# A change to a kernel

A Trainium2 kernel in raw Bass. Each change is traced through the code before it is run; then its result is given, and at the end why.

## The kernel

This version passes the check below. Parts that the changes do not touch are left out, as marked.

~~~python
import concourse.bass as bass
from concourse import mybir
from contextlib import ExitStack
P = 128
class Steps:
    def __init__(self, engine, sem):
        self.engine, self.sem, self.value, self.offset = engine, sem, 0, 0
    def mark(self, instruction):
        self.value += 1
        instruction.then_inc(self.sem, 1)
    def wait(self):
        self.engine.wait_ge(self.sem, self.value + self.offset)
    def wait_but_last(self):
        self.engine.wait_ge(self.sem, self.value + self.offset - 1)
    def done(self, instruction):
        self.mark(instruction)
        self.wait()
    def enter(self, index, per_turn):
        self.begun, self.per_turn, self.offset = self.value, per_turn, index * per_turn
    def leave(self, turns):
        assert self.value == self.begun + self.per_turn, self.value - self.begun
        self.value, self.offset = self.begun + turns * self.per_turn, 0
def gnn_moe_kernel(nc, x, src, dst, edge_weight, W, bias, W_gat, att_src, att_dst, b_gat,
                   ln_gamma, ln_beta, W1, b1, W2, b2, edge_index, out):
    F32, I32, F16, BF16 = mybir.dt.float32, mybir.dt.int32, mybir.dt.float16, mybir.dt.bfloat16
    ALU, ACT, AX = mybir.AluOpType, mybir.ActivationFunctionType, mybir.AxisListType.X
    ds = bass.ds
    N, D = x.shape
    KD = D // P
    NT = -(-N // P)
    N_LAST = N - (NT - 1) * P
    NP_ = NT * P
    E1 = src.shape[0]
    HALF = 13
    G = 2 * HALF
    NG = -(-E1 // (P * G))
    C1 = NG * G
    E1_LAST = E1 - (P - 1) * C1
    U = 8
    K1 = -(-((P * C1 + (P - 1) * NT) // P) // U) * U
    L = -(-(P * G + 2 * (P - 1) * NT) // P // 2) * 2
    EX, _, HID = W1.shape
    KH = HID // P
    HEADS = att_src.shape[0]
    CH = HEADS * EX
    ROW = CH + 2 * HEADS
    E2 = edge_index.shape[1]
    C2E = E2 // P
    C2 = NT + C2E
    U2 = 12
    T2 = -(-C2 // U2)
    C2T = T2 * U2
    CG = -(-C2T // NG)
    SUB = 4
    SUBS = U2 // SUB
    LOOPS = -(-NT // U2)
    COUNT_TURNS = 3
    RANK_0 = COUNT_TURNS
    PLACE_TURN = RANK_0 + T2
    MOVE_0 = PLACE_TURN + 1
    MARK_0 = MOVE_0 + T2
    SLOTS = 6
    C2G = -(-C2 // SLOTS) * SLOTS
    NS = CH + HEADS
# ... lines 65 to 68 left out
    LN_EPS = 1e-5
    BIG = 1e30
    MIDDLE = float(NP_ // 2)
    NO_CHUNK = 4096.0
    GROUPS4 = -(-NT // 4)
    BLK = 512
    TB = BLK // P
    NBLK = NT // TB
    assert NT == NBLK * TB + 1 and NP_ // 2 <= 2048
    ctx = ExitStack()
    with ctx:
        def sb(name, shape, dt=F32):
            return ctx.enter_context(nc.sbuf_tensor(name, shape, dt))
        def sem(name):
            return ctx.enter_context(nc.semaphore(name))
        h_dram = nc.dram_tensor("h_rows", [NP_, D], F32, kind="Internal").ap()
        gat_dram = nc.dram_tensor("gat_rows", [NP_, ROW], F32, kind="Internal").ap()
        sums_dram = nc.dram_tensor("gat_sums", [P * C2, NS], F32, kind="Internal").ap()
        rows_dram = nc.dram_tensor("gat_key_rows", [C2T, 2, P], F16, kind="Internal").ap()
        y_dram = nc.dram_tensor("expert_rows", [NP_, EX, D], F32, kind="Internal").ap()
        xs = sb("xs", [P, NT, D])
        big_t = sb("big_t", [P, KD * NP_])
        big_w = sb("big_w", [P, 2 * EX * KD * HID])
        big_h = sb("big_h", [P, 2 * KH * BLK])
        big_g = sb("big_g", [P, max(C2G * ROW, (C2T + 1) * NT)])
        big_y = sb("big_y", [P, 2 * TB * D])
        REGION = max(4 * K1 + 9 * C1, (4 * HEADS + 3) * C2)
        region = sb("region", [P, REGION])
        def part(place, start, shape, dt=F32):
            n = 1
            for s in shape:
                n *= s
            words = n if dt in (F32, I32) else -(-n // 2)
            assert start + words <= place.shape[1], (place.shape, start, shape)
            v = place[:, start:start + words]
            if dt is not F32:
                v = v.bitcast(dt)
            if len(shape) == 2:
                v = v.rearrange("p (a b) -> p a b", b=shape[1])
            elif len(shape) == 3:
                v = v.rearrange("p (a b c) -> p a b c", b=shape[1], c=shape[2])
            return v, start + words
        xT, _ = part(big_t, 0, [KD, NP_])
        ind5, n_ = part(big_t, 0, [T5, C1])
        at5, n_ = part(big_t, n_, [T5, C1])
        in5, n_ = part(big_t, n_, [T5, C1])
        rows2, n_ = part(big_t, 0, [2, U2, 2 * P], F16)
        rows2 = rows2.rearrange("p s u (v e) -> p s u v e", v=2)
        olT0, n_ = part(big_t, n_, [U2, P])
        rsel, n_ = part(big_t, n_, [U2, NT])
        same, n_ = part(big_t, n_, [U2, P], F16)
        ocol, n_ = part(big_t, 0, [U2, C2], F16)
        olane2, n_ = part(big_t, n_, [U2, P], F16)
        oval2, n_ = part(big_t, n_, [U2, P], F16)
        V20, _ = part(big_t, 0, [NS, C2])
        W1_sb, n_ = part(big_w, 0, [KD, EX, HID])
        W2_sb, _ = part(big_w, n_, [EX, KH, D])
        cum1, _ = part(big_w, 0, [NT, C1], F16)
        OH, n_ = part(big_w, 0, [C2T, NT], BF16)
        CT, n_ = part(big_w, n_, [C2T, NT], BF16)
        TK = C2T // 3
        key_rows, _ = part(big_w, n_, [3, 2 * P], F16)
        key_rows = key_rows.rearrange("p b (v e) -> p b v e", v=2)[0:TK, :, :, :]
        VS, _ = part(big_w, 0, [C2, NS])
        h_ff, _ = part(big_h, 0, [2, KH, BLK])
        olane1, _ = part(big_h, 0, [2, HALF, P])
        GT, _ = part(big_g, 0, [C2G, ROW])
        ochunk, n_ = part(big_g, 0, [2, HALF, L])
        pay_oh, n_ = part(big_g, n_, [2, HALF, 2 * L])
        PT, _ = part(big_g, 0, [C2T + 1, NT])
# ... lines 139 to 142 left out
        idx_s, n_ = part(region, 0, [K1], I32)
        w_s, n_ = part(region, n_, [K1])
        loc_s, n_ = part(region, n_, [K1])
        pack_i, n_ = part(region, n_, [K1], I32)
        n_sorting = n_
        lane1, n_ = part(region, n_, [C1])
        chunk1, n_ = part(region, n_, [C1])
        payload, n_ = part(region, n_, [2, C1])
        n_ranked = n_
        src1, n_ = part(region, n_, [C1], I32)
        dst1, n_ = part(region, n_, [C1], I32)
        tile1, n_ = part(region, n_, [C1])
        place1, n_ = part(region, n_, [C1])
        tmp1, n_ = part(region, n_, [C1], I32)
        ol1, n_ = part(region, n_ranked, [CG, P], BF16)
        lo2, n_ = part(region, n_, [C2T])
        hi2, n_ = part(region, n_, [C2T])
        val2, n_ = part(region, n_, [C2T + LOOPS * U2])
        pos2, n_ = part(region, n_sorting, [C2T])
        lane2, n_ = part(region, n_, [C2T + LOOPS * U2])
        col2, n_ = part(region, n_, [C2T + LOOPS * U2])
        tmp2, n_ = part(region, n_, [C2T])
        tmp2i, n_ = part(region, n_, [C2T], I32)
        ad_e, n_ = part(region, 0, [HEADS, C2])
        e_e, n_ = part(region, n_, [HEADS, C2])
        f_e, n_ = part(region, n_, [HEADS, C2])
        s_e, n_ = part(region, n_, [HEADS, C2])
        keep, n_ = part(region, n_, [C2])
        drop_f, n_ = part(region, n_, [C2])
        drop_r, n_ = part(region, n_, [C2])
        ident = sb("ident", [P, P])
# ... lines 174 to 195 left out
        keyc2 = sb("keyc2", [P, C2T])
# ... lines 197 to 208 left out
        msgs, n_ = part(big_m, 0, [U, D])
# ... lines 210 to 213 left out
        key2 = sb("key2", [P, C2], I32)
        src2 = sb("src2", [P, C2], I32)
# ... lines 216 to 223 left out
        key_tile, _ = part(starts, 0, [C2], I32)
        node_sums, n_ = part(big_m, 0, [NT, NS])
        agg, n_ = part(big_m, n_, [NT, CH])
        agg2, n_ = part(big_m, n_, [NT, CH])
        sc4 = sb("sc4", [P, EX, NT])
        gate = sb("gate", [P, EX, NT])
        rank4 = sb("rank4", [P, EX, NT])
        pair = bucket
        gT, n_ = part(big_g, 0, [NT, P])
        gT = gT[0:EX, :, :]
        diag, n_ = part(big_g, n_, [4, P])
        y_in = [part(big_h, i * EX * D, [EX, D])[0] for i in range(4)] + [part(big_w, C2 * NS + i * EX * D, [EX, D])[0] for i in range(2)]
        YS = len(y_in)
        bank = [ctx.enter_context(nc.psum_tensor(f"bank{i}", [P, 512], F32)) for i in range(8)]
        AGG = 4
        def agg_bank(u):
            return bank[(0, 1, 4, 5)[u % AGG]][:, 0:D]
        names = """ld_src ld_dst ld_wt ld_x ld_w ld_keys ld_ffw pads_set consts dve_step pool_step
            counts_ready counts_mm ends_ready ends_mm geq_ready geq_mm
# ... lines 243 to 254 left out
        S = {n: sem(n) for n in names}
# ... lines 256 to 264 left out
        def _(sp):
            sp.wait_ge(S["pads_set"], 1)
            for place, array, landed in ((src1, src, "ld_src"), (dst1, dst, "ld_dst"),
                                         (payload[:, 0, :], edge_weight, "ld_wt")):
                sp.dma_start(place[0:P - 1, :], array[0:(P - 1) * C1].rearrange("(p c) -> p c", c=C1)).then_inc(S[landed], 16)
                sp.dma_start(place[P - 1:P, 0:E1_LAST], array[(P - 1) * C1:E1].rearrange("(p c) -> p c", p=1)).then_inc(S[landed], 16)
            sp.dma_start(xs[:, 0:NT - 1, :], x[0:(NT - 1) * P, :].rearrange("(t p) d -> p t d", p=P)).then_inc(S["ld_x"], 16)
            sp.dma_start(xs[0:N_LAST, NT - 1, :], x[(NT - 1) * P:N, :]).then_inc(S["ld_x"], 16)
# ... lines 273 to 293 left out
            def load_rows(k, side):
                sp.dma_start(rows2[:, side, :, :, :], rows_dram[ds(k * U2, U2), :, :].unsqueeze(0).to_broadcast([P, U2, 2, P])
                             ).then_inc(rows_landed[side], 16)
# ... lines 297 to 309 left out
            def store_y(tile0, tiles, e, nth):
                sp.wait_ge(S["y_ready"], nth)
                sp.dma_start(y_dram[ds(tile0 * P, tiles * P), e, :].rearrange("(t p) d -> p t d", p=P),
                             y_sb[:, e % 2, 0:tiles, :]).then_inc(y_stored[e % 2], 16)
# ... lines 314 to 317 left out
                store_y(NBLK * TB, 1, e, NBLK * EX + e + 1)
            for s in range(2):
                sp.wait_ge(y_stored[s], 16 * (EX // 2) * (NBLK + 1))
            sp.wait_ge(S["down_mm"], 2 * TB + EX * (NBLK * TB + 1))
            def load_y(t):
                sp.dma_start(y_in[t % YS], y_dram[t * P:(t + 1) * P, :, :]).then_inc(y_loaded[t % YS], 16)
            for t in range(YS):
                load_y(t)
            sp.wait_ge(S["sums_ready"], 1)
            sp.dma_start(sums_dram.rearrange("(p c) s -> p (c s)", p=P), VS.rearrange("p c s -> p (c s)")).then_inc(S["sums_sent"], 16)
            for t in range(NT):
                sp.wait_ge(S["out_ready"], t + 1)
                rows = P if t < NT - 1 else N_LAST
                sp.dma_start(out[t * P:t * P + rows, :], xs[0:rows, t, :]).then_inc(S["out_sent"], 16)
                if t + YS < NT:
                    load_y(t + YS)
            sp.wait_ge(S["out_sent"], 16 * NT)
        @block.gpsimd
        def _(pool):
            steps = Steps(pool, S["pool_step"])
            steps.mark(pool.memset(xs[:, NT - 1, :], 0.0))
            for v in (src1, dst1, payload[:, 0, :]):
                steps.mark(pool.memset(v, 0))
            steps.wait()
            pool.nop().then_inc(S["pads_set"], 1)
            steps.mark(pool.memset(ident[:, :], 0.0))
# ... lines 344 to 348 left out
            for v, pattern, cm in ((iota16[:, :], [[1, 512]], 0), (iota_k[:, :], [[1, K1]], 0), (iota_p[:, :], [[0, 1]], 1)):
                steps.mark(pool.iota(v, pattern=pattern, base=0, channel_multiplier=cm, allow_small_or_imprecise_dtypes=True))
            steps.wait()
            steps.mark(pool.memset(first_g[:, :, 0:1], 0.0))
            steps.mark(pool.affine_select(out=ident[:, :], in_=ident[:, :], compare_op=ALU.not_equal, fill=1.0, base=0,
# ... lines 354 to 357 left out
            steps.mark(pool.iota(src2[:, 0:NT], pattern=[[P, NT]], base=0, channel_multiplier=1))
            steps.wait()
            steps.done(pool.memset(tri16[:, :], 1.0))
            steps.done(pool.affine_select(out=tri16[:, :], in_=tri16[:, :], compare_op=ALU.is_gt, fill=0.0, base=0,
# ... lines 362 to 368 left out
            with pool.Fori(0, NT // T5) as i:
                for u in range(T5):
                    pool.wait_ge(S["in_ready"], 1 + i * T5 + (u + 1))
                    pool.wait_ge(S["place_added"], T5 + i * T5 + u)
                    pool.nop(nofuse=True)
                    pool.tensor_tensor(place1, place1, in5[:, u, :], ALU.add).then_inc(S["place_added"], 1)
            pool.wait_ge(S["ranks_done"], 1)
            pool.wait_ge(S["ld_keys"], 32)
            steps.mark(pool.memset(lo2, -1.0))
            steps.mark(pool.memset(hi2, -1.0))
            steps.mark(pool.memset(val2, 0.0))
            steps.wait()
            steps.mark(pool.tensor_copy(lo2[:, 0:C2], key2[:, :]))
            steps.mark(pool.memset(keyc2[:, :], 0.0))
            steps.mark(pool.tensor_copy(hi2[:, 0:C2], key_tile))
            steps.mark(pool.tensor_scalar(val2[:, 0:C2], src2[:, :], MIDDLE, None, ALU.subtract))
            steps.wait()
            steps.done(pool.tensor_scalar(keyc2[:, 0:C2], hi2[:, 0:C2], float(P), MIDDLE, ALU.mult, ALU.subtract))
            steps.mark(pool.tensor_tensor(keyc2[:, 0:C2], keyc2[:, 0:C2], lo2[:, 0:C2], ALU.add))
            steps.mark(pool.memset(val2[:, C2T:C2T + NT], 1.0))
            steps.wait()
            pool.nop().then_inc(S["keys_ready"], 1)
            with pool.Fori(0, NG) as g:
                pool.wait_ge(S["hots_used"], g * 2 + 1)
                steps.enter(g, 1)
                steps.done(pool.tensor_copy(lane_now[:, :], lane1[:, ds(g * G, HALF)]))
                steps.leave(NG)
                pool.nop(nofuse=True)
                for c in range(HALF):
                    last = pool.tensor_scalar(olane1[:, 0, c, :], iota_k[:, 0:P], lane_now[:, c:c + 1], None, ALU.is_equal)
                last.then_inc(S["lane_hots_ready"], 1)
            pool.wait_ge(S["edges_ready"], 1)
            for u in range(T5):
                pool.wait_ge(h_sent[u], 16 * (NT // T5))
            def gather_turn(turn, side, slots, rows, numbers, table, free, copied, landed):
                pool.tensor_copy(idx_turn[:, side, 0:slots], numbers[:, ds(turn * slots, slots)]).then_inc(copied, 1)
                pool.wait_ge(copied, turn + 1)
                for u in range(slots):
                    pool.wait_ge(free, turn * slots + (u + 1))
                    pool.nop(nofuse=True)
                    pool.indirect_dma_start(rows[:, u, :], None, table,
                                            bass.IndirectOffsetOnAxis(ap=idx_turn[:, side, u:u + 1], axis=0)).then_inc(landed[u], 16)
            def gather_all(turns, *how):
                with pool.Fori(0, turns // 2) as i:
                    gather_turn(i * 2, 0, *how)
                    gather_turn(i * 2 + 1, 1, *how)
                for turn in range(turns // 2 * 2, turns):
                    gather_turn(turn, 0, *how)
# ... lines 417 to 420 left out
            gather_all(C2G // SLOTS, SLOTS, gat_slot, src_sorted, gat_dram, S["gat_free"], S["gat_idx_copied"], gat_in)
            pool.wait_ge(S["sums_sent"], 16)
            for t in range(NT):
                pool.indirect_dma_start(node_sums[:, t, :], None, sums_dram,
                                        bass.IndirectOffsetOnAxis(ap=endpos[:, t:t + 1], axis=0)).then_inc(sums_in, 16)
        def ln_act(act, which):
            out_rows = (lambda i, u: h_out[:, u, :]) if which == "a" else (lambda i, u: GT[:, ds(i * T5 + u, 1), 0:CH])
            def copy(i, u):
                act.wait_ge(S[f"xn_T_{which}"], T5 + i * T5 + (u + 1))
                act.wait_ge(S[f"proj_mm_{which}"], i * T5 + (u + 1))
                if which == "b":
                    act.wait_ge(S["xT_done"], i * T5 + (u + 1))
                view = bank[u][:, 0:D].rearrange("p (k n) -> p k n", k=KD)
                nc.scalar.activation(xnT[:, u, :, :], view, ACT.Copy).then_inc(S[f"xnT_copied_{which}"], 1)
            def take(i, u, first):
                act.wait_ge(S[f"proj_mm_{which}"], T5 + i * T5 + (u + 1))
                if which == "a" and not first:
                    act.wait_ge(h_sent[u], i * 16)
                width = D if which == "a" else CH
                nc.scalar.activation(out_rows(i, u), bank[5 + u % 3][:, 0:width], ACT.Copy).then_inc(S[f"proj_taken_{which}"], 1)
            def turn(i, first=False):
                for u in range(T5 + 1):
                    if u < T5:
                        copy(i, u)
                    if u:
                        take(i, u - 1, first)
# ... lines 447 to 450 left out
        def _(act):
# ... lines 452 to 461 left out
            nc.scalar.activation(rstd[:, 1, :], rstd[:, 0, :], ACT.Sqrt).then_inc(S["std_a"], 1)
            ln_act(act, "a")
            for n in range(6):
                act.wait_ge(S["keys_T"], n + 1)
                nc.scalar.activation(key_rows[:, n // 2, n % 2, :], bank[n][0:TK, 0:P], ACT.Copy).then_inc(S["keys_T_copied"], 1)
            act.wait_ge(S["keys_ready"], 1)
            def group_leaves(g, side):
                act.wait_ge(S["hots_used"], g * 2 + 4)
                act.wait_ge(S["group_T_mm"], g + 1)
                nc.scalar.activation(group_sb[:, :, :], bank[3 + side][:, 0:2 * L].rearrange("p (v l) -> p v l", v=2),
                                     ACT.Copy).then_inc(S["group_copied"], 1)
            def counts_leave(g):
                act.wait_ge(S["cnt_mm"], g + 2)
                nc.scalar.activation(CT[:, ds(g * CG, CG), :], bank[0][:, 0:CG * NT].rearrange("p (u t) -> p u t", u=CG),
                                     ACT.Copy).then_inc(S["cnt_copied"], 1)
            def group_T_leaves(g):
                act.wait_ge(S["group_T_mm"], g + 2)
                act.wait_ge(S["moved_mm"], g + 2)
                nc.scalar.activation(group_T[:, :, :], bank[5][0:L, 0:2 * P].rearrange("p (v l) -> p v l", v=2),
                                     ACT.Copy).then_inc(S["group_T_copied"], 1)
            def squares(g):
                for u in range(CG):
                    last = nc.scalar.activation(ol1[:, u, :], iota16[:, 0:P], ACT.Square, scale=-1.0, bias=lo2[:, ds(g * CG + u, 1)])
                last.then_inc(S["squares_ready"], 1)
            def sort_turn(g, side, first=False):
                if not first:
                    group_leaves(g - 1, 1 - side)
                    counts_leave(g - 1)
                squares(g)
                if not first:
                    group_T_leaves(g - 1)
                act.wait_ge(S["squares_ready"], g + 1)
                nc.scalar.activation(ol1, ol1, ACT.Relu, scale=-2.0, bias=ones[:, 0:1]).then_inc(S["ol_ready"], 1)
            sort_turn(0, 0, True)
            sort_turn(1, 1)
# ... lines 497 to 502 left out
            def row_hots(i, side, first):
                k = i * 2 + side
                act.wait_ge(rows_landed[side], i * 16 + 16)
                if not first:
                    act.wait_ge(S["r_mm"], k - 1)
                nc.scalar.activation(olT[side], rows2[:, side, :, 0, :], ACT.Square, scale=-1.0, bias=iota_p[:, 0:1]).then_inc(S["olT_squares"], 1)
                act.wait_ge(S["olT_squares"], k + 1)
                nc.scalar.activation(olT[side], olT[side], ACT.Relu, scale=-2.0, bias=ones[:, 0:1]).then_inc(S["olT_ready"], 1)
# ... lines 511 to 534 left out
            def hidden(tokens, e, up_before, down_before):
                act.wait_ge(S["down_mm"], 2 * TB + down_before)
                for j in range(KH):
                    act.wait_ge(S["up_mm"], up_before + (j + 1))
                    nc.scalar.activation(h_ff[:, e % 2, j, 0:tokens], bank[j][:, 0:tokens], ACT.Gelu,
                                         bias=b1_sb[:, e, j:j + 1]).then_inc(S["up_free"], 1)
            def rows(tiles, e, down_before, stored_before):
                if stored_before is not None:
                    act.wait_ge(y_stored[e % 2], stored_before)
                for t in range(tiles):
                    act.wait_ge(S["down_mm"], 2 * TB + down_before + (t + 1))
                    nc.scalar.activation(y_sb[:, e % 2, t, :], bank[4 + t][:, 0:D], ACT.Copy).then_inc(S["down_taken"], 1)
                act.wait_ge(S["down_taken"], TB + down_before + tiles)
                act.nop().then_inc(S["y_ready"], 1)
            def block_act(i, first):
                for e in range(EX + 1):
                    if e < EX:
                        hidden(BLK, e, (i * EX + e) * KH, (i * EX + (e - 1)) * TB)
                    if e:
                        stored = None if first and e - 1 < 2 else (i * (EX // 2) + (e - 1) // 2) * 16
                        rows(TB, e - 1, (i * EX + (e - 1)) * TB, stored)
# ... lines 556 to 569 left out
            act.wait_ge(S["wexp_in"], 1)
            nc.scalar.activation(gate[:, :, :], gate[:, :, :], ACT.Exp).then_inc(S["wexp_out"], 1)
            act.wait_ge(S["gate_ready"], 1)
            for j in range(GROUPS4):
                tiles = min(4, NT - j * 4)
                act.wait_ge(S["gate_T"], j + 1)
                nc.scalar.activation(gT[:, 4 * j:4 * j + tiles, :],
                                     bank[2 + j % 2][0:EX, 0:tiles * P].rearrange("p (t n) -> p t n", n=P), ACT.Copy).then_inc(S["gate_T_copied"], 1)
                for t in range(4 * j, 4 * j + tiles):
                    if t >= 4:
                        act.wait_ge(S["gb_mm"], t - 3)
                    nc.scalar.activation(diag[:, t % 4, :], ident[:, :], ACT.Copy, scale=gate[:, EX - 1, t:t + 1]).then_inc(S["diag_ready"], 1)
        def ln_pe(pe, which):
            rhs = w_sb if which == "a" else wgat_sb
            width = D if which == "a" else CH
            def transpose(i, u):
                pe.wait_ge(S[f"xn_ready_{which}"], i * T5 + (u + 1))
                pe.wait_ge(S[f"xnT_copied_{which}"], i * T5 + (u + 1))
                for k in range(KD):
                    last = nc.tensor.transpose(bank[u][:, k * P:(k + 1) * P], xn[:, u, k * P:(k + 1) * P], ident[:, :])
                last.then_inc(S[f"xn_T_{which}"], 1)
            def project(i, u):
                pe.wait_ge(S[f"xnT_copied_{which}"], T5 + i * T5 + (u + 1))
                pe.wait_ge(S[f"proj_taken_{which}"], i * T5 + (u + 1))
                for k in range(KD):
                    last = nc.tensor.matmul(bank[5 + u % 3][:, 0:width], xnT[:, u, k, :], rhs[:, k, :],
                                            start=(k == 0), stop=(k == KD - 1))
                last.then_inc(S[f"proj_mm_{which}"], 1)
            with pe.Fori(0, NT // T5) as i:
                for u in range(T5 + 1):
                    if u < T5:
                        transpose(i, u)
                    if u:
                        project(i, u - 1)
            pe.wait_ge(S[f"proj_taken_{which}"], 2 + NT)
        @block.tensor
        def _(pe):
# ... lines 607 to 634 left out
            def sum_half(g, side, half):
                if half == 0:
                    pe.wait_ge(S["group_copied"], g + 1)
                    pe.wait_ge(S["lane_hots_ready"], g + 1)
                pe.wait_ge(S["hots_ready"], g * 2 + (half + 1))
                for c in range(HALF):
                    last = nc.tensor.matmul(bank[3 + side][:, 0:2 * L], olane1[:, half, c, :], pay_oh[:, half, c, :],
                                            start=(half == 0 and c == 0), stop=(half == 1 and c == HALF - 1))
                last.then_inc(S["hots_used"], 1)
            def transpose_group(g):
                pe.wait_ge(S["group_copied"], g + 3)
                for v in range(2):
                    last = nc.tensor.transpose(bank[5][0:L, v * P:(v + 1) * P], group_sb[:, v, :], ident[:, :])
                last.then_inc(S["group_T_mm"], 1)
            def move_group(g, side):
                pe.wait_ge(S["group_T_copied"], g + 1)
                pe.wait_ge(S["ogc_ready"], g + 1)
                for v in range(2):
                    last = nc.tensor.matmul(bank[6 + v][:, 0:K1], group_T[:, v, :], ogc[:, side, :], start=False, stop=False)
                last.then_inc(S["moved_mm"], 1)
# ... lines 655 to 678 left out
            def sum_chunk(turn, u):
                pe.wait_ge(S["onehot_ready"], turn * U + (u + 1))
                pe.wait_ge(S["agg_free"], turn * U + (u + 1))
                pe.wait_ge(gathered[u], turn * 16 + 16)
                nc.tensor.matmul(agg_bank(u), S1[:, u, :], msgs[:, u, :], start=True, stop=True).then_inc(S["slots_free"], 1)
            def move(k, q, into):
                pe.wait_ge(S["perm_scaled"], k * SUBS + (q + 2))
                pe.wait_ge(S["perm_ready"], k * SUBS + (q + 1))
                for u in range(q * SUB, (q + 1) * SUB):
                    last = nc.tensor.matmul(into[:, 0:C2], oval2[:, u, :], ocol[:, u, :], start=False, stop=False)
                last.then_inc(S["perm_used"], 1)
# ... lines 690 to 699 left out
            def rank_turn(i, side):
                k = i * 2 + side
                for u in range(U):
                    sum_chunk(k + RANK_0, u)
                    if u == 0:
                        pe.wait_ge(S["olT_ready"], k + 1)
                        pe.wait_ge(S["r_used"], k + 1)
                        for c in range(U2):
                            last = nc.tensor.matmul(bank[6 + side][:, c * NT:(c + 1) * NT], olT[side][:, c, :],
                                                    PT[:, ds(k * U2 + c, 1), :].rearrange("p a t -> p (a t)"), start=True, stop=True)
                        last.then_inc(S["r_mm"], 1)
# ... lines 711 to 717 left out
            def move_turn(k, into):
                for u in range(U):
                    sum_chunk(k + MOVE_0, u)
                    if u in (3, 5, 7):
                        move(k, (u - 3) // 2, into)
# ... lines 723 to 732 left out
            def up(tokens, e, off, up_before):
                for j in range(KH):
                    pe.wait_ge(S["up_free"], up_before + (j + 1))
                    for k in range(KD):
                        last = nc.tensor.matmul(bank[j][:, 0:tokens], W1_sb[:, k, e, j * P:(j + 1) * P],
                                                xT[:, k, ds(off, tokens)], start=(k == 0), stop=(k == KD - 1))
                    last.then_inc(S["up_mm"], 1)
            def down(tiles, e, up_before, taken):
                pe.wait_ge(S["up_free"], up_before + 2 * KH)
                for t in range(tiles):
                    pe.wait_ge(S["down_taken"], taken + t)
                    for j in range(KH):
                        last = nc.tensor.matmul(bank[4 + t][:, 0:D], h_ff[:, e % 2, j, t * P:(t + 1) * P], W2_sb[:, e, j, :],
                                                start=(j == 0), stop=(j == KH - 1))
                    last.then_inc(S["down_mm"], 1)
# ... lines 748 to 756 left out
            def exchange(q):
                k, shift = exchanges[q]
                pe.wait_ge(S["cols_ready"], q + 1)
                nc.tensor.transpose(bank[6][0:k, 0:P], edge_cols[:, 0, 0:k], ident[:, :])
                nc.tensor.transpose(bank[6][0:k, P:2 * P], edge_cols[:, 1, 0:k], ident[:, :]).then_inc(S["cols_T"], 1)
                pe.wait_ge(S["across_ready"], q + 1)
                nc.tensor.transpose(bank[7][:, 0:k], across[0:k, 2, shift:shift + P], ident[0:k, 0:k]).then_inc(S["across_T"], 1)
            pe.wait_ge(S["down_taken"], TB + NBLK * EX * TB)
            exchange(0)
# ... lines 766 to 777 left out
            for j in range(GROUPS4 + 1):
# ... lines 779 to 787 left out
                for t in range(4 * j - 4, min(4 * j, NT)):
                    if t >= 4:
                        pe.wait_ge(S["gb_used"], t - 3)
                    rows = bank[(0, 1, 4, 5)[t % 4]][:, 0:D]
                    nc.tensor.matmul(rows, gT[:, t, :], b2_sb[:, :], start=True, stop=False)
                    pe.wait_ge(S["diag_ready"], t + 1)
                    pe.wait_ge(y_loaded[t % YS], 16 * (t // YS + 1))
                    nc.tensor.matmul(rows, diag[:, t % 4, :], y_in[t % YS][:, EX - 1, :], start=False, stop=True).then_inc(S["gb_mm"], 1)
        @block.vector
        def _(dve):
            steps = Steps(dve, S["dve_step"])
            V = nc.vector
            dve.nop().then_inc(S["agg_free"], AGG)
            dve.nop().then_inc(S["r_used"], 2)
            dve.nop().then_inc(S["gat_free"], SLOTS)
            dve.nop().then_inc(S["xT_done"], T5)
            dve.nop().then_inc(S["in_ready"], 1)
            dve.wait_ge(S["consts"], 1)
            dve.wait_ge(S["ld_src"], 32)
# ... lines 807 to 814 left out
            def statistics(which):
                with dve.Fori(0, NT // T5) as i:
                    steps.enter(i, T5)
                    for u in range(T5):
                        t = ds(i * T5 + u, 1)
                        steps.mark(V.bn_stats(stats[:, t, :].rearrange("p a s -> p (a s)"), xs[:, t, :].rearrange("p a d -> p (a d)")))
                    steps.leave(NT // T5)
                steps.wait()
                for t in range(NT):
                    steps.mark(V.bn_aggr(mv[:, t, :], stats[:, t, :]))
                steps.wait()
                inverse_deviation(rstd, mv[:, :, 1], which)
            def apply_turn(i, which, keep_before):
                for u in range(T5):
                    t = ds(i * T5 + u, 1)
                    if keep_before:
                        keep_transposed(i - 1, u)
                    dve.wait_ge(S[f"xn_T_{which}"], i * T5 + (u + 1))
                    V.tensor_scalar(xn[:, u, :], xs[:, t, :].rearrange("p a d -> p (a d)"),
                                    mv[:, t, 0:1].rearrange("p a s -> p (a s)"), rstd[:, 3, t],
                                    ALU.subtract, ALU.mult).then_inc(S[f"xn_ready_{which}"], 1)
            def keep_transposed(i, u):
                dve.wait_ge(S["xnT_copied_b"], T5 + i * T5 + (u + 1))
                V.tensor_copy(xT[:, :, ds((i * T5 + u) * P, P)], xnT[:, u, :, :]).then_inc(S["xT_done"], 1)
            def inverse_deviation(r, variance, which):
                steps.done(V.tensor_scalar(r[:, 0, :], variance, LN_EPS, None, ALU.add))
                dve.nop().then_inc(S[f"var_{which}"], 1)
                dve.wait_ge(S[f"std_{which}"], 1)
                steps.done(V.reciprocal(r[:, 2, :], r[:, 1, :]))
                steps.done(V.tensor_tensor(r[:, 3, :], r[:, 2, :], r[:, 2, :], ALU.mult))
                steps.done(V.tensor_tensor(r[:, 3, :], r[:, 3, :], r[:, 0, :], ALU.mult))
                steps.done(V.tensor_scalar(r[:, 3, :], r[:, 3, :], -0.5, 1.5, ALU.mult, ALU.add))
                steps.done(V.tensor_tensor(r[:, 3, :], r[:, 3, :], r[:, 2, :], ALU.mult))
            dve.wait_ge(S["ld_x"], 32)
            statistics("a")
            with dve.Fori(0, NT // T5) as i:
                steps.enter(i, 2 * T5)
                for u in range(T5):
                    steps.mark(V.tensor_scalar(ind5[:, u, :], tile1, iota_k[:, ds(i * T5 + u, 1)], None, ALU.is_equal))
                apply_turn(i, "a", False)
                steps.wait()
                for u in range(T5):
                    steps.mark(V.tensor_tensor_scan(cum1[:, ds(i * T5 + u, 1), :].rearrange("p a c -> p (a c)"),
                                                    ones[:, 0:1].to_broadcast([P, C1]), ind5[:, u, :], 0.0, ALU.mult, ALU.add))
                steps.wait()
                steps.leave(NT // T5)
            ends = cum1.rearrange("p b (g c) -> p b g c", c=G)[:, :, :, G - 1]
# ... lines 862 to 866 left out
            steps.mark(V.tensor_copy(flat[5], bank[1][:, 0:NT * NG]))
            steps.wait()
            steps.done(V.tensor_tensor_scan(flat[1], first_g[:, :, :].rearrange("p b g -> p (b g)"), flat[5],
                                            0.0, ALU.mult, ALU.add))
# ... lines 871 to 889 left out
            for g in range(NG):
                steps.mark(V.tensor_tensor_scan(by_g[1][:, g, :], ones[:, 0:NT], by_g[0][:, g, :], 0.0, ALU.mult, ALU.add))
            steps.wait()
            steps.done(V.tensor_tensor(by_g[0][:, :, :], by_g[1][:, :, :], by_g[0][:, :, :], ALU.subtract))
            steps.done(V.tensor_tensor(cnt[4][:, :, :], by_g[0][:, :, :].rearrange("p g b -> p b g"), cnt[3][:, :, :], ALU.subtract))
# ... lines 895 to 909 left out
            steps.done(V.tensor_copy(end_col[:, :], bank[2][0:NT, 0:1]))
            V.tensor_scalar(geq, iota_k[0:NT, :], end_col[:, 0:1], None, ALU.is_ge).then_inc(S["geq_ready"], 1)
            dve.wait_ge(S["geq_mm"], 1)
            steps.done(V.tensor_scalar(tile_of_chunk[:, :], bank[3][0:1, 0:K1], float(NT - 1), None, ALU.min))
            with dve.Fori(0, NT // T5) as i:
                steps.enter(i, T5)
                dve.wait_ge(S["in_ready"], i * T5 + 1)
                for u in range(T5):
                    b = ds(i * T5 + u, 1)
                    steps.mark(V.tensor_tensor(at5[:, u, :].rearrange("p (g c) -> p g c", c=G),
                                               cum1[:, b, :].rearrange("p a (g c) -> p (a g) c", c=G),
                                               cnt[5][:, b, :].rearrange("p a g -> p (a g)").unsqueeze(2).to_broadcast([P, NG, G]),
                                               ALU.add))
                steps.wait()
                for u in range(T5):
                    dve.wait_ge(S["place_added"], i * T5 + (u + 1))
                    V.scalar_tensor_tensor(in5[:, u, :], tile1, iota_k[:, ds(i * T5 + u, 1)], at5[:, u, :],
                                           ALU.is_equal, ALU.mult).then_inc(S["in_ready"], 1)
                steps.leave(NT // T5)
            dve.wait_ge(S["place_added"], T5 + NT)
            steps.done(V.tensor_copy(tmp1, place1))
            steps.done(V.tensor_single_scalar(src1, tmp1, P - 1, ALU.bitwise_and))
            steps.mark(V.tensor_copy(lane1, src1))
            steps.done(V.tensor_single_scalar(tmp1, tmp1, 7, ALU.logical_shift_right))
            steps.mark(V.tensor_copy(chunk1, tmp1))
            dve.wait_ge(S["ld_keys"], 32)
            steps.done(V.tensor_single_scalar(key_tile, key2[:, :], 7, ALU.logical_shift_right))
            steps.done(V.tensor_single_scalar(key2[:, :], key2[:, :], P - 1, ALU.bitwise_and))
            dve.nop().then_inc(S["ranks_done"], 1)
            def hots_turn(g, side):
                for half in range(2):
                    dve.wait_ge(S["hots_used"], g * 2 + (half + 1))
                    col = ds(g * G + half * HALF, HALF)
                    bc = lambda v, n: v.unsqueeze(2).to_broadcast([P, HALF, n])
                    steps.mark(V.tensor_tensor(ochunk[:, half, :, :], iota16[:, 0:L].unsqueeze(1).to_broadcast([P, HALF, L]),
                                               bc(chunk1[:, col], L), ALU.is_equal))
                    if half:
                        V.tensor_tensor(olane1[:, half, :, :], iota16[:, 0:P].unsqueeze(1).to_broadcast([P, HALF, P]),
                                        bc(lane1[:, col], P), ALU.is_equal)
                    steps.wait()
                    view = pay_oh[:, half, :, :].rearrange("p c (v l) -> p c v l", v=2)
                    for v in range(2):
                        last = V.tensor_tensor(view[:, :, v, :], ochunk[:, half, :, :], bc(payload[:, v, col], L), ALU.mult)
                    last.then_inc(S["hots_ready"], 1)
                dve.wait_ge(S["moved_mm"], g + 1)
                V.tensor_scalar(ogc[:, side, :], iota_k[0:L, :], global_chunk[0:L, 2, ds(g, 1)], None,
                                ALU.is_equal).then_inc(S["ogc_ready"], 1)
                V.tensor_tensor(OH[:, ds(g * CG, CG), :], iota16[:, 0:NT].unsqueeze(1).to_broadcast([P, CG, NT]),
                                hi2[:, ds(g * CG, CG)].unsqueeze(2).to_broadcast([P, CG, NT]), ALU.is_equal).then_inc(S["tile_hots_ready"], 1)
            dve.wait_ge(S["keys_ready"], 1)
            with dve.Fori(0, NG // 2) as i:
                steps.enter(i, 4)
                for side in range(2):
                    hots_turn(i * 2 + side, side)
                steps.leave(NG // 2)
            dve.wait_ge(S["moved_all"], 1)
# ... lines 966 to 971 left out
            def dest_hots(turn, u):
                c = ds(turn * U + u, 1)
                V.tensor_scalar(S1[:, u, :], iota_k[:, 0:P], loc_s[:, c], w_s[:, c], ALU.is_equal, ALU.mult).then_inc(S["onehot_ready"], 1)
            def tiles_of(turn):
                return nc.values_load_multi_w_load_instructions(
                    tile_of_chunk[0:1, ds(turn * U, U)], engines=[mybir.EngineType.DVE], min_val=0, max_val=NT - 1,
                    skip_runtime_bounds_check_because="a count of buckets, of which the smaller of it and NT - 1 was taken")[1]
            def sum_chunk(turn, tiles, u, last=False):
                dve.wait_ge(S["slots_free"], U + turn * U + (u + 1))
                dve.wait_ge(S["agg_free"], AGG + turn * U + u)
                acc = xs[:, ds(tiles[u], 1), :].rearrange("p a d -> p (a d)")
                V.tensor_tensor(acc, acc, agg_bank(u), ALU.add).then_inc(S["agg_free"], 1)
                if not last:
                    dest_hots(turn + 1, u)
# ... lines 986 to 1057 left out
            def move_hots(k, q):
                dve.wait_ge(S["perm_used"], k * SUBS + (q + 1))
                for u in range(q * SUB, (q + 1) * SUB):
                    last = V.tensor_scalar(ocol[:, u, :], iota16[:, 0:C2], col2[:, ds(k * U2 + u, 1)], None, ALU.is_equal)
                last.then_inc(S["perm_ready"], 1)
            def move_turn(k, last=False):
                tiles = tiles_of(k + MOVE_0)
                for u in range(U):
                    sum_chunk(k + MOVE_0, tiles, u, last)
                    if u in (0, 2, 4):
                        move_hots(k, u // 2)
# ... lines 1069 to 1124 left out
            def spread(initial):
                for h in range(HEADS):
                    steps.mark(V.tensor_tensor_scan(ad_e[:, h, :], keep, s_e[:, h, :], initial(h), ALU.mult, ALU.add))
                steps.wait()
# ... lines 1129 to 1134 left out
            def scan_max(o, flags, initial, reverse):
                for h in range(HEADS):
                    a, b, c = o[:, h, :], flags, e_e[:, h, :]
                    if reverse:
                        a, b, c = a[:, ::-1], b[:, ::-1], c[:, ::-1]
                    steps.mark(V.tensor_tensor_scan(a, b, c, initial(h), ALU.add, ALU.max))
                steps.wait()
# ... lines 1142 to 1159 left out
            def scan_sums(initial):
                for s in range(NS):
                    steps.mark(V.tensor_tensor_scan(VS[:, :, s], keep, V20[:, s, :], initial(s), ALU.mult, ALU.add))
                steps.wait()
# ... lines 1164 to 1174 left out
            def row(i):
                return gam_b[:, i, :].unsqueeze(1).to_broadcast([P, NT, CH])
            def node(v):
                return v.unsqueeze(2).to_broadcast([P, NT, CH])
# ... lines 1179 to 1194 left out
            for a in range(EX):
                for b in range(a + 1, EX):
                    steps.done(V.tensor_tensor(pair[:, 0, :], sc4[:, a, :], sc4[:, b, :], ALU.is_ge))
                    steps.mark(V.tensor_tensor(rank4[:, b, :], rank4[:, b, :], pair[:, 0, :], ALU.add))
                    steps.mark(V.scalar_tensor_tensor(rank4[:, a, :], rank4[:, a, :], 1.0, pair[:, 0, :], ALU.add, ALU.subtract))
                    steps.wait()
            flat_r = rank4[:, :, :].rearrange("p e t -> p (e t)")
            steps.done(V.tensor_scalar(flat_r, flat_r, 2.0, None, ALU.is_lt))
# ... lines 1203 to 1209 left out
            steps.done(V.tensor_tensor(gate[:, :, :], gate[:, :, :], pair[:, 3, :].unsqueeze(1).to_broadcast([P, EX, NT]), ALU.mult))
            dve.nop().then_inc(S["gate_ready"], 1)
            for t0 in range(0, NT, 2):
                pair_ = range(t0, min(t0 + 2, NT))
                for t in pair_:
                    dve.wait_ge(y_loaded[t % YS], 16 * (t // YS + 1))
                for e in range(EX - 1):
                    for t in pair_:
                        steps.mark(V.scalar_tensor_tensor(xs[:, t, :], y_in[t % YS][:, e, :], gate[:, e, t:t + 1], xs[:, t, :],
                                                          ALU.mult, ALU.add))
                        if len(pair_) == 2:
                            steps.wait_but_last()
                        else:
                            steps.wait()
                for t in pair_:
                    dve.wait_ge(S["gb_mm"], t + 1)
                    if t == t0 + 1:
                        steps.wait()
                    V.tensor_tensor(xs[:, t, :], xs[:, t, :], bank[(0, 1, 4, 5)[t % 4]][:, 0:D], ALU.add).then_inc(S["gb_used"], 1)
                    if t >= 1:
# ... lines 1230 to 1233 left out
_NAMES = ["x", "src", "dst", "edge_weight", "L0_gnn_W", "L0_gnn_bias", "L0_ffn_W_gat", "L0_ffn_att_src", "L0_ffn_att_dst",
          "L0_ffn_b_gat", "L0_ffn_ln_gamma", "L0_ffn_ln_beta", "L0_ffn_W1", "L0_ffn_b1", "L0_ffn_W2", "L0_ffn_b2",
          "L0_ffn_edge_index"]
def kernel(**inputs):
# ... lines 1238 to 1243 left out
    for name in _NAMES:
        a = _np.ascontiguousarray(inputs[name])
        arrays[f"in_{name}"] = a
        args.append(nc.dram_tensor(f"in_{name}", a.shape, _mybir.dt.from_np(a.dtype), kind="ExternalInput").ap())
    shape = inputs["x"].shape
    args.append(nc.dram_tensor("out_rows", shape, _mybir.dt.float32, kind="ExternalOutput").ap())
# ... lines 1250 to 1252 left out
~~~

## The check

Each version is built for the chip and then run in the instruction-level simulator with its race detector on. The run must end, and the outputs must be finite and agree with the reference within bounds. A version can fail by a data race, a semaphore race, a deadlock, NaN or inf, wrong values, a read of memory that it has not written, or a refusal by the build. The simulator fills memory that was never written with NaN and refuses most reads of bytes that still belong to an earlier tile.

## Change 1, to the kernel above

~~~diff
--- before.py
+++ after.py
@@ -149,15 +149,17 @@
         chunk1, n_ = part(region, n_, [C1])
         payload, n_ = part(region, n_, [2, C1])
         n_ranked = n_
-        src1, n_ = part(region, n_, [C1], I32)
         dst1, n_ = part(region, n_, [C1], I32)
         tile1, n_ = part(region, n_, [C1])
+        n_tiled = n_
+        src1, n_ = part(region, n_, [C1], I32)
         place1, n_ = part(region, n_, [C1])
         tmp1, n_ = part(region, n_, [C1], I32)
-        ol1, n_ = part(region, n_ranked, [CG, P], BF16)
-        lo2, n_ = part(region, n_, [C2T])
+        lo2, n_ = part(region, n_ranked, [C2T])
         hi2, n_ = part(region, n_, [C2T])
+        assert n_ <= n_tiled
         val2, n_ = part(region, n_, [C2T + LOOPS * U2])
+        ol1, n_ = part(region, n_, [CG, P], BF16)
         pos2, n_ = part(region, n_sorting, [C2T])
         lane2, n_ = part(region, n_, [C2T + LOOPS * U2])
         col2, n_ = part(region, n_, [C2T + LOOPS * U2])
@@ -231,9 +233,10 @@
         pair = bucket
         gT, n_ = part(big_g, 0, [NT, P])
         gT = gT[0:EX, :, :]
-        diag, n_ = part(big_g, n_, [4, P])
-        y_in = [part(big_h, i * EX * D, [EX, D])[0] for i in range(4)] + [part(big_w, C2 * NS + i * EX * D, [EX, D])[0] for i in range(2)]
-        YS = len(y_in)
+        diag, n_ = part(big_g, n_, [8, P])
+        y_in = [part(place, start + i * EX * D, [EX, D])[0]
+                for place, start, slots in ((big_h, 0, 4), (big_w, C2 * NS, 2), (big_t, 0, 6), (big_g, n_, 2)) for i in range(slots)]
+        YS, Y_FIRST = len(y_in), 6
         bank = [ctx.enter_context(nc.psum_tensor(f"bank{i}", [P, 512], F32)) for i in range(8)]
         AGG = 4
         def agg_bank(u):
@@ -321,10 +324,13 @@
             sp.wait_ge(S["down_mm"], 2 * TB + EX * (NBLK * TB + 1))
             def load_y(t):
                 sp.dma_start(y_in[t % YS], y_dram[t * P:(t + 1) * P, :, :]).then_inc(y_loaded[t % YS], 16)
-            for t in range(YS):
+            for t in range(Y_FIRST):
                 load_y(t)
             sp.wait_ge(S["sums_ready"], 1)
             sp.dma_start(sums_dram.rearrange("(p c) s -> p (c s)", p=P), VS.rearrange("p c s -> p (c s)")).then_inc(S["sums_sent"], 16)
+            sp.wait_ge(S["sums_sent"], 16)
+            for t in range(Y_FIRST, YS):
+                load_y(t)
             for t in range(NT):
                 sp.wait_ge(S["out_ready"], t + 1)
                 rows = P if t < NT - 1 else N_LAST
@@ -373,21 +379,6 @@
                     pool.nop(nofuse=True)
                     pool.tensor_tensor(place1, place1, in5[:, u, :], ALU.add).then_inc(S["place_added"], 1)
             pool.wait_ge(S["ranks_done"], 1)
-            pool.wait_ge(S["ld_keys"], 32)
-            steps.mark(pool.memset(lo2, -1.0))
-            steps.mark(pool.memset(hi2, -1.0))
-            steps.mark(pool.memset(val2, 0.0))
-            steps.wait()
-            steps.mark(pool.tensor_copy(lo2[:, 0:C2], key2[:, :]))
-            steps.mark(pool.memset(keyc2[:, :], 0.0))
-            steps.mark(pool.tensor_copy(hi2[:, 0:C2], key_tile))
-            steps.mark(pool.tensor_scalar(val2[:, 0:C2], src2[:, :], MIDDLE, None, ALU.subtract))
-            steps.wait()
-            steps.done(pool.tensor_scalar(keyc2[:, 0:C2], hi2[:, 0:C2], float(P), MIDDLE, ALU.mult, ALU.subtract))
-            steps.mark(pool.tensor_tensor(keyc2[:, 0:C2], keyc2[:, 0:C2], lo2[:, 0:C2], ALU.add))
-            steps.mark(pool.memset(val2[:, C2T:C2T + NT], 1.0))
-            steps.wait()
-            pool.nop().then_inc(S["keys_ready"], 1)
             with pool.Fori(0, NG) as g:
                 pool.wait_ge(S["hots_used"], g * 2 + 1)
                 steps.enter(g, 1)
@@ -397,6 +388,11 @@
                 for c in range(HALF):
                     last = pool.tensor_scalar(olane1[:, 0, c, :], iota_k[:, 0:P], lane_now[:, c:c + 1], None, ALU.is_equal)
                 last.then_inc(S["lane_hots_ready"], 1)
+            pool.wait_ge(S["ld_keys"], 32)
+            steps.done(pool.memset(val2, 0.0))
+            steps.mark(pool.tensor_scalar(val2[:, 0:C2], src2[:, :], MIDDLE, None, ALU.subtract))
+            steps.mark(pool.memset(val2[:, C2T:C2T + NT], 1.0))
+            steps.wait()
             pool.wait_ge(S["edges_ready"], 1)
             for u in range(T5):
                 pool.wait_ge(h_sent[u], 16 * (NT // T5))
@@ -578,7 +574,9 @@
                 for t in range(4 * j, 4 * j + tiles):
                     if t >= 4:
                         act.wait_ge(S["gb_mm"], t - 3)
-                    nc.scalar.activation(diag[:, t % 4, :], ident[:, :], ACT.Copy, scale=gate[:, EX - 1, t:t + 1]).then_inc(S["diag_ready"], 1)
+                    for e in range(2):
+                        last = nc.scalar.activation(diag[:, t % 4 * 2 + e, :], ident[:, :], ACT.Copy, scale=gate[:, EX - 2 + e, t:t + 1])
+                    last.then_inc(S["diag_ready"], 1)
         def ln_pe(pe, which):
             rhs = w_sb if which == "a" else wgat_sb
             width = D if which == "a" else CH
@@ -792,7 +790,9 @@
                     nc.tensor.matmul(rows, gT[:, t, :], b2_sb[:, :], start=True, stop=False)
                     pe.wait_ge(S["diag_ready"], t + 1)
                     pe.wait_ge(y_loaded[t % YS], 16 * (t // YS + 1))
-                    nc.tensor.matmul(rows, diag[:, t % 4, :], y_in[t % YS][:, EX - 1, :], start=False, stop=True).then_inc(S["gb_mm"], 1)
+                    for e in range(2):
+                        last = nc.tensor.matmul(rows, diag[:, t % 4 * 2 + e, :], y_in[t % YS][:, EX - 2 + e, :], start=False, stop=(e == 1))
+                    last.then_inc(S["gb_mm"], 1)
         @block.vector
         def _(dve):
             steps = Steps(dve, S["dve_step"])
@@ -845,6 +845,9 @@
                 steps.done(V.tensor_tensor(r[:, 3, :], r[:, 3, :], r[:, 0, :], ALU.mult))
                 steps.done(V.tensor_scalar(r[:, 3, :], r[:, 3, :], -0.5, 1.5, ALU.mult, ALU.add))
                 steps.done(V.tensor_tensor(r[:, 3, :], r[:, 3, :], r[:, 2, :], ALU.mult))
+            dve.wait_ge(S["ld_keys"], 32)
+            steps.done(V.tensor_single_scalar(key_tile, key2[:, :], 7, ALU.logical_shift_right))
+            steps.done(V.tensor_single_scalar(key2[:, :], key2[:, :], P - 1, ALU.bitwise_and))
             dve.wait_ge(S["ld_x"], 32)
             statistics("a")
             with dve.Fori(0, NT // T5) as i:
@@ -926,15 +929,21 @@
                     V.scalar_tensor_tensor(in5[:, u, :], tile1, iota_k[:, ds(i * T5 + u, 1)], at5[:, u, :],
                                            ALU.is_equal, ALU.mult).then_inc(S["in_ready"], 1)
                 steps.leave(NT // T5)
+            dve.wait_ge(S["in_ready"], 1 + NT)
+            for v, pad in ((lo2, -1.0), (hi2, -1.0), (keyc2[:, :], 0.0)):
+                steps.mark(V.memset(v[:, C2:C2T], pad))
+            steps.mark(V.tensor_copy(lo2[:, 0:C2], key2[:, :]))
+            steps.done(V.tensor_copy(hi2[:, 0:C2], key_tile))
+            steps.done(V.tensor_scalar(keyc2[:, 0:C2], hi2[:, 0:C2], float(P), MIDDLE, ALU.mult, ALU.subtract))
+            steps.done(V.tensor_tensor(keyc2[:, 0:C2], keyc2[:, 0:C2], lo2[:, 0:C2], ALU.add))
+            dve.nop().then_inc(S["keys_ready"], 1)
             dve.wait_ge(S["place_added"], T5 + NT)
             steps.done(V.tensor_copy(tmp1, place1))
             steps.done(V.tensor_single_scalar(src1, tmp1, P - 1, ALU.bitwise_and))
             steps.mark(V.tensor_copy(lane1, src1))
             steps.done(V.tensor_single_scalar(tmp1, tmp1, 7, ALU.logical_shift_right))
             steps.mark(V.tensor_copy(chunk1, tmp1))
-            dve.wait_ge(S["ld_keys"], 32)
-            steps.done(V.tensor_single_scalar(key_tile, key2[:, :], 7, ALU.logical_shift_right))
-            steps.done(V.tensor_single_scalar(key2[:, :], key2[:, :], P - 1, ALU.bitwise_and))
+            steps.wait()
             dve.nop().then_inc(S["ranks_done"], 1)
             def hots_turn(g, side):
                 for half in range(2):
@@ -956,7 +965,6 @@
                                 ALU.is_equal).then_inc(S["ogc_ready"], 1)
                 V.tensor_tensor(OH[:, ds(g * CG, CG), :], iota16[:, 0:NT].unsqueeze(1).to_broadcast([P, CG, NT]),
                                 hi2[:, ds(g * CG, CG)].unsqueeze(2).to_broadcast([P, CG, NT]), ALU.is_equal).then_inc(S["tile_hots_ready"], 1)
-            dve.wait_ge(S["keys_ready"], 1)
             with dve.Fori(0, NG // 2) as i:
                 steps.enter(i, 4)
                 for side in range(2):
@@ -1213,7 +1221,7 @@
                 pair_ = range(t0, min(t0 + 2, NT))
                 for t in pair_:
                     dve.wait_ge(y_loaded[t % YS], 16 * (t // YS + 1))
-                for e in range(EX - 1):
+                for e in range(EX - 2):
                     for t in pair_:
                         steps.mark(V.scalar_tensor_tensor(xs[:, t, :], y_in[t % YS][:, e, :], gate[:, e, t:t + 1], xs[:, t, :],
                                                           ALU.mult, ALU.add))
~~~

### Trace

1. Hunks in the order of the diff.
 - `region`: the order becomes `dst1, tile1, src1, place1, tmp1`; `lo2, hi2` start at `n_ranked`, then `val2`, then `ol1`.
 - `diag` grows to 8 slots; `y_in` grows to 14 slots (6 in `big_t`, 2 in `big_g`).
 - SP: 6 early `load_y`, 8 more after `sums_sent`.
 - Pool: the key block goes, with its `keys_ready` increment; `val2` is filled after the `lane_hots_ready` loop.
 - ACT and PE: two experts through `diag`. DVE: `range(EX - 2)`.
 - DVE: `key_tile`/`key2` shift and mask move before `statistics`.
 - DVE: `lo2`, `hi2`, `keyc2` and `keys_ready` come before the `place_added` wait; `steps.wait()` is added before `ranks_done`; the DVE wait on `keys_ready` goes.

2. Sizes. The dimensions are not printed, so they are bounded from code that builds. `bank[u]` for u < T5 beside `bank[5 + u % 3]` suggests T5 = 5. NT = 4·NBLK + 1, a multiple of 5 with NP_//2 <= 2048, gives NT = 25 for more than one block. With D = 256, `big_t` holds 2·3200 = 6400 words and must hold 3·5·C1, so C1 <= 426. A consistent set is NG = 16, C1 = 416, K1 = 448, C2 = 281, C2T = 288, CG = 18, LOOPS·U2 = 36, EX = 4, HEADS = 4. These are inferred values, used as an example.

3. Offsets from `n_ranked` in words: `dst1` 0..416, `tile1` 416..832, `src1` 832..1248, `place1` 1248..1664, `tmp1` 1664..2080. The overlay: `lo2` 0..288, `hi2` 288..576, `val2` 576..900, `ol1` 900 to 900 + 18·64 = 2052. The assert 576 <= 832 holds. `ol1` lies over `src1`, `place1` and most of `tmp1`.

4. Are `lo2` and `hi2` written while `tile1` is still read? The last reader is DVE's `V.scalar_tensor_tensor(in5..., tile1, ...)`, which increments `in_ready`. That starts at 1 and gains NT, and `dve.wait_ge(S["in_ready"], 1 + NT)` asks for 26. Pool reads `in5` and `place1`, not `tile1`. This pair is ordered by that wait.

5. Is `val2` safe? Pool writes it after `pool.wait_ge(S["ranks_done"], 1)` and its NG loop. `ranks_done` now follows `steps.wait()`, so DVE's `tmp1`, `src1`, `lane1` and `chunk1` work has completed. The memset is `steps.done`; the two later writes cover 0..281 and 288..313, which are disjoint.

6. Is `ol1` safe? ACT writes it in `squares(0)` and the following Relu. The nearest printed waits ahead are `keys_T`, n + 1 for six transposes, and `act.wait_ge(S["keys_ready"], 1)`. With `first=True`, `group_leaves`, `counts_leave` and `group_T_leaves` are skipped, so their waits do not apply. The next printed engine wait is `squares_ready >= 1`, ACT's own.

7. What did `keys_ready` mean before? Pool raised it after `ranks_done`, so `place1` was final and the `tmp1`/`src1` work was issued earlier on DVE. After the change DVE raises it with `dve.nop().then_inc(S["keys_ready"], 1)`, and only then runs `dve.wait_ge(S["place_added"], T5 + NT)`.

8. Run the last trip of the place loop, i = 4. DVE issues the multiply for u = 4 once `place_added >= 25`, and `in_ready` then reaches 26. Pool adds tile 20 when `in_ready >= 1 + 20 + 1 = 22` and tile 24 when it is >= 26, each with `pool.tensor_tensor(place1, place1, in5[:, u, :], ALU.add)`. So at `in_ready = 26` Pool still owes at least the add of tile 24, and up to five adds are owed (25 of 30 reached). DVE fills `lo2`, `hi2`, `keyc2` and raises `keys_ready` without any wait on those adds.

9. After `keys_ready`, DVE still performs `tensor_copy(tmp1, place1)`, `src1 = tmp1 & 127`, `tensor_copy(lane1, src1)`, the shift of `tmp1`, and `tensor_copy(chunk1, tmp1)`. ACT's first square at u = 0 writes words 900..964, inside `src1`; u = 6 writes 1284..1348, inside `place1`; u = 17 writes 1988..2052, inside `tmp1`. Nothing printed makes ACT wait on `place_added` or `ranks_done`. The Trainium skill's overview says the engines run in parallel and synchronise only through semaphores.

10. Could the transposes order it indirectly? The PE lines with `keys_T` are left out. They consume keys made available by `keys_ready`, and the diff changes none of them; in the printed lines, increments that depend on `ranks_done` (`lane_hots_ready`, `hots_used`) are consumed in `sum_half`, and ACT first asks `hots_used >= 4` in `sort_turn(1, 1)`, after `squares(0)`. Do other dimensions avoid the overlap? With REGION = 4·K1 + 9·C1, exactly 5·C1 words follow `n_ranked`. `ol1` must end within them, and `lo2`/`hi2` alone stop at or below 2·C1. With C2T = 240 and CG = 15, `ol1` is 756..1716 and meets all three arrays. Only a much larger `(4 * HEADS + 3) * C2` could clear it.

11. Early key work. `key_tile` lies in `starts`, whose other uses are left out, so its survival until the copy to `hi2` cannot be judged. The dependent pair on `key2` is separated by `steps.done`.

12. Tail. `V20` and `VS` are consumed before `sums_sent >= 16`, so `y_in` slots 6 to 11 in `big_t` (6·1024 = 6144 <= 6400) have no later reader of `V20`. `big_g`: 3200 + 1024 + 2048 = 6272, against max(6768, 7225), fits. Slot 6 + t reuse is by `out_ready` of tile t; 16·(t // YS + 1) matches its loads.

13. Two diag matmuls: t = 4 overwrites slots 0 and 1 after `gb_mm >= 1`, which is attached to the second matmul of t = 0. TensorE matmuls complete in program order according to the Trainium skill's TensorE page, so both reads are finished. `stop=(e == 1)` closes the group; `diag_ready` is on the second activation, and ACT's strict FIFO queue keeps the pair together. Experts 0 and 1 on DVE plus 2 and 3 on PE count each once.

14. Weighing: the unordered accesses of steps 8 and 9 come first. ACT's writes to `ol1` are expected to meet Pool's and DVE's work on `place1`, `src1` and `tmp1` with no semaphore between them, which a race detector should report before any wrong values are compared. The remaining doubt is the inferred sizes and the unseen PE lines.

Verdict before the run: it fails with a data race (chance of passing: 12 in 100).

### Result

The version failed with a data race.

~~~text
RaceCondition: Single-core race (core 0)
WRITE(region) without proper synchronization with prior op WRITE(region) which is Pool instruction #52, but this WRITE is only synchronized with Pool instructions through #47.
Prior Instruction I-399 :  PL TensorTensor out=[dt.float32@region_set+4672:[[5504, 128], [1, 416]]] in=[dt.float32@region_set+4672:[[5504, 128], [1, 416]], dt.float32@big_t_set+5824:[[6400, 128], [1, 416]]] op=AluOpType.add  update:S[place_added]++1
Current Instruction I-977 : ACT Activation out=[dt.bfloat16@region_set+9288:[[11008, 128], [1, 128]]] in=[dt.float16@iota16_set:[[512, 128], [1, 128]], dt.float32@region_set+3429:[[5504, 128], [1, 1]], -1, 0] func=ActivationFunctionType.Square 
~~~

## Trying a fix

Steps 8 to 10 found this. Pool's prior I-399 adds `in5` into `place1` at 4672; ACT's I-977 squares into `ol1`, bfloat16 offset 9288, word 4644, crossing it. ACT needs a wait on `ranks_done`, which also covers `src1` and `tmp1`; delaying `keys_ready` would undo the early key work.

~~~diff
--- before.py
+++ after.py
@@ -461,5 +461,5 @@
                 act.wait_ge(S["keys_T"], n + 1)
                 nc.scalar.activation(key_rows[:, n // 2, n % 2, :], bank[n][0:TK, 0:P], ACT.Copy).then_inc(S["keys_T_copied"], 1)
-            act.wait_ge(S["keys_ready"], 1)
+            act.wait_ge(S["ranks_done"], 1)
             def group_leaves(g, side):
                 act.wait_ge(S["hots_used"], g * 2 + 4)
~~~

DVE raises `ranks_done` after `place_added` reaches T5 + NT and `steps.wait()`, so Pool's adds and DVE's `tmp1`, `src1`, `lane1` and `chunk1` work precede the squares. It also follows the key writes, so dropping ACT's `keys_ready` wait loses no order. DVE needs nothing from ACT's squares before it, so no cycle shows. The remaining risk is left-out code: other uses of `starts` under the earlier `key_tile`, and readers of the later `val2`. Chance of passing: 76 in 100.

The patched version passed the check.

The pass confirms that the missing order was ACT's, and step 11's doubt about `starts` made no failure. The replaced wait cures the fault: `ranks_done` follows both the adds and DVE's rank work. It gives up only the overlap of ACT's first squares with the end of ranking; the early `keys_ready` stays. After the patch no printed line waits on `keys_ready`; any wait that still uses it is in the lines left out. The printed lines show no second place to mend. The patched version was not run on a chip.

## Why change 1 failed

The deciding rule is in the Trainium skill's overview: the engines run in parallel and only semaphores order them, so bytes that change their user need a wait that follows the old user's last access.

Before the change Pool raised `keys_ready` itself, after waiting for `ranks_done`, so ACT's one wait on it covered the rank buffers as well. On a chip the overlap could lose ranks; that was not run.

The trace in hindsight. Steps 8 and 9 decided it. Three steps are false in a detail. Step 10 says that `hots_used` is consumed in `sum_half`, which raises it; ACT, DVE and Pool wait on it. It also says that a much larger `(4 * HEADS + 3) * C2` could clear the overlap. `REGION` moves no array, and the assert holds `C2T` to at most `C1`, so `ol1` starts at or below 3·C1 + `LOOPS * U2`, before the end of `tmp1` at 5·C1 in this shape; only a smaller `C2T` could make `ol1` end before `src1`. Step 12 says that the reuse of slot 6 + t is by `out_ready` of tile t; after that wait SP runs `load_y(t + YS)`, which refills slot t % 14, as `YS` is 14. The order is still sound, and the verdict did not use it. Step 2 lists "K1 = 448" as an inferred value; the formula floors first, so (53248 + 3175)//128 = 440, and the row of 5504 words in the message, 4·440 + 9·416, agrees. The relative offsets do not use it.

The message bears out C1 = 416, T5 = 5 and `ol1` at 900 past `n_ranked`, so the overlap is the one that step 3 gives. Steps 10 and 11 touched left-out lines (the PE key transposes, and `starts`); the verdict did not rest on `starts`, the message shows that the unseen PE lines gave no order, and the patched version passed with the early key work in place.

To carry over. When a ready signal is raised earlier and by another engine, list every buffer its waiters overwrite, and check that each old user of those bytes is still finished before the waiter writes them, by this signal or by another wait; that the data it announces is ready is not enough.
